# A change to a kernel

A Trainium2 kernel in Tile. Each change is traced through the code before it is run; then its result is given, and at the end why.

## The kernel

This version passes the check below. Parts that the changes do not touch are left out, as marked.

~~~python
from contextlib import ExitStack, nullcontext
import concourse.bass as bass
import concourse.tile as tile
from concourse import mybir
from concourse.masks import make_identity
from concourse._compat import with_exitstack
F32 = mybir.dt.float32
F16 = mybir.dt.float16
BF = mybir.dt.bfloat16
I32 = mybir.dt.int32
U32 = mybir.dt.uint32
AF = mybir.ActivationFunctionType
ALU = mybir.AluOpType
AX = mybir.AxisListType
PSUM = bass.MemoryType.PSUM
P = 128
NCK = 8
LB = P * NCK
NE = 14
XS = 256.0
HS = 4096.0
WS = 4096.0
class Stream:
    def __init__(self, gen, n, tc=None, boost=0):
        self.gen, self.n, self.done, self.alive = gen, float(n), 0, True
        self.tc, self.boost = tc, boost
        self.knot = (0, 0.0)
        self.off = 0.0
    def at(self):
        if self.off:
            return self.off + (1.0 - self.off) * self.done / self.n
        n0, f0 = self.knot
        if self.done < n0:
            return f0 * self.done / n0
        return f0 + (1.0 - f0) * (self.done - n0) / (self.n - n0)
    def step(self):
        try:
            with self.tc.high_priority(offset=self.boost) if self.boost else nullcontext():
                next(self.gen)
            self.done += 1
        except StopIteration:
            self.alive = False
def merge(streams):
    streams = [s for s in streams if s is not None]
    while True:
        live = [s for s in streams if s.alive]
        if not live:
            return
        min(live, key=lambda s: s.at()).step()
@with_exitstack
def mamba_moe_kernel(
    ctx: ExitStack,
    tc: tile.TileContext,
    x,
    in_w,
    conv_w,
    conv_b,
    norm_w,
    out_w,
    dt_bias,
    a_log,
    d_skip,
    router_w,
    rms_w,
    w1,
    w2,
    rms_ws,
    w1s,
    w2s,
    out,
    segs=None,
    boosts=(100, 100),
    b3=100,
    fl=0.1,
    fx=0.4,
    fn=1.0,
    ex=3,
    eh=0,
    ey=0,
    offc=0.0,
    gd=True,
    m3=True,
    mt=True,
    L0=3,
    ca=2,
    cb_=6,
    ns=36,
    xl=2,
    es=0,
    sq=True,
    sqt="ract",
    mk=False,
    sb=True,
    b9=1000,
    LL=3,
    NL=2,
    pre=(4, 6, 6),
    cs=3,
    ygb=5,
    rb=3,
    wb=10,
    off=0.5,
    spm=True,
    q0="dve",
    nd=8,
    cqp=8,
    od="pool",
    od0="sp",
):
    nc = tc.nc
    NB = x.shape[0]
    if segs is None:
        segs = [2] * ((NB - 2) // 2) + [1] * (2 - NB % 2) if NB > 2 else [1] * NB
    seg_lo = [sum(segs[:i]) for i in range(len(segs))]
    seg_end = [lo + n - 1 for lo, n in zip(seg_lo, segs)]
    seg_of = [i for i, n in enumerate(segs) for _ in range(n)]
    xf = x.rearrange("b l d -> (b l) d")
    of = out.rearrange("b l d -> (b l) d")
    def pool(name, bufs, **kw):
        return ctx.enter_context(tc.tile_pool(name=name, bufs=bufs, **kw))
    cp = pool("const", 1)
    sp = pool("work", 2)
    pp = pool("ps", 1, space=PSUM)
    def psk(name):
        return pp.tile([P, 512], F32, tag="k", name=name, bufs=4)
    def psu(name):
        return pp.tile([P, 512], F32, tag="u", name=name, bufs=1)
    def pst(name):
        return pp.tile([P, 512], F32, tag="t", name=name, bufs=1)
    def mm(o, l, r, start=True, stop=True):
        return nc.tensor.matmul(o, lhsT=l, rhs=r, start=start, stop=stop)
    class Order:
        cur = None
        group = []
        prev = []
    def table(kind, bi):
        ins = bi.ins
        if Order.cur != kind:
            Order.prev, Order.group, Order.cur = Order.group, [], kind
        info = mybir.DependencyInfo(mybir.DependencyClass.NoSync, mybir.DependencyReason.DATA)
        deps = Order.prev if not Order.group else Order.group[:1]
        for d in deps:
            tc.add_manual_dep(ins, d.name, info, reason="activation table order")
        Order.group.append(ins)
        return bi
    def silu(o, i, scale=1.0):
        return table("S", nc.scalar.activation(o, i, AF.Silu, scale=scale))
    def exp(o, i, scale=1.0):
        return table("E", nc.scalar.activation(o, i, AF.Exp, scale=scale))
    marks = {}
    def behind(key):
        return tc.issue_after(marks[key]) if key in marks else nullcontext()
    B = [dict() for _ in range(NB)]
    def load_x(b):
        xT = B[b]["xT"] = sp.tile([P, 2, 2, 4, P], F16, tag="xT", name=f"xT{b}", bufs=3)
        for h in range(2):
            first = b == 0 and h == 1
            xt = sp.tile([P, 512], F32, tag="cq" if first else "xt", name=f"xt{b}_{h}", bufs=3 if first else 1)
            nc.sync.dma_start(
                xt.rearrange("p (c d) -> p c d", d=P), xf[b * LB + h * 512 : b * LB + (h + 1) * 512, :].rearrange("(c p) d -> p c d", p=P)
            )
            x16 = sp.tile([P, 2, 512], F16, tag="yt" if first else "x16", name=f"x16_{b}_{h}", bufs=2 if first else 1)
            if b < xl:
                nc.scalar.activation(x16[:, 0, :], xt, AF.Copy, scale=XS)
                nc.vector.scalar_tensor_tensor(x16[:, 1, :], xt, XS, x16[:, 0, :], ALU.mult, ALU.subtract)
            else:
                nc.scalar.activation(xt, xt, AF.Copy, scale=XS)
                nc.scalar.copy(x16[:, 0, :], xt)
                nc.gpsimd.tensor_tensor(x16[:, 1, :], xt, x16[:, 0, :], ALU.subtract)
            marks["x"] = nc.sync.dma_start_transpose(xT[:, h].rearrange("p s c d -> p (s c) d"), x16.rearrange("p s n -> p (s n)")).ins
            yield
    wi_raw = sp.tile([P, 772], F32, tag="act", name="wi_raw", bufs=3)
# ... lines 173 to 176 left out
    ident = cp.tile([P, P], F32, name="ident")
    make_identity(nc, ident)
    cmask = sp.tile([P, P], F32, tag="cq", name="cmask", bufs=3)
    nc.gpsimd.memset(cmask, 1.0)
    nc.gpsimd.affine_select(out=cmask, in_=cmask, compare_op=ALU.is_ge, fill=0.0, base=0, pattern=[[1, P]], channel_multiplier=-1)
    tri_i = cp.tile([P, P], BF, name="tri_i")
    nc.vector.tensor_copy(tri_i, cmask)
    tri_s = cp.tile([P, P], BF, name="tri_s")
    nc.vector.tensor_tensor(tri_s, cmask, ident, ALU.subtract)
    ident_b = cp.tile([P, P], BF, name="ident_b")
    nc.vector.tensor_copy(ident_b, ident)
    if not mk:
        negm = cp.tile([P, P], BF, name="negm")
        nc.gpsimd.memset(negm, 0.0)
        nc.gpsimd.affine_select(out=negm, in_=negm, compare_op=ALU.is_ge, fill=-30000.0, base=0, pattern=[[1, P]], channel_multiplier=-1)
    one_c = cp.tile([P, 1], F32, name="one_c")
    nc.vector.memset(one_c, 1.0)
    ones = cp.tile([P, P], BF, name="ones")
    nc.vector.memset(ones, 1.0)
    sel = cp.tile([P, 2, 4, 4], BF, name="sel")
# ... lines 197 to 208 left out
    sel_e = cp.tile([P, 4, 2, P], BF, name="sel_e")
# ... lines 210 to 213 left out
    wi_s = sp.tile([P, 772], F32, tag="act", name="wi_s", bufs=3)
    nc.scalar.activation(wi_s, wi_raw, AF.Copy, scale=WS)
    wi = cp.tile([P, 2, 772], F16, name="wi")
    nc.vector.tensor_copy(wi[:, 0, :], wi_s)
    nc.vector.tensor_tensor(wi[:, 1, :], wi_s, wi[:, 0, :], ALU.subtract)
    dtb = cp.tile([P, 4], F32, name="dtb")
    nc.sync.dma_start(dtb, dt_bias.partition_broadcast(P))
    alog = cp.tile([P, 4], F32, name="alog")
    nc.sync.dma_start(alog, a_log.partition_broadcast(P))
    aneg = cp.tile([P, 4], F32, name="aneg")
    exp(aneg, alog)
    nc.vector.tensor_scalar_mul(aneg, aneg, -1.0)
    cw_raw = cp.tile([P, 4, 4], F32, name="cw_raw")
    for k in range(4):
        nc.sync.dma_start(cw_raw[:, k, :], conv_w[k].rearrange("(c p) -> p c", p=P))
    cw = cp.tile([P, 4, 4], F32, name="cw")
    nc.vector.tensor_scalar_mul(cw, cw_raw, 1.0 / (XS * WS))
    cb = cp.tile([P, 4], F32, name="cb")
    nc.sync.dma_start(cb, conv_b.rearrange("(c p) -> p c", p=P))
    drow = cp.tile([P, 4], F32, name="drow")
    nc.sync.dma_start(drow, d_skip.partition_broadcast(P))
    dvec = cp.tile([P, 2], F32, name="dvec")
    for k in range(2):
        nc.vector.tensor_copy(dvec[64 * k : 64 * k + 64, :], drow[64 * k : 64 * k + 64, k:4:2])
    nw = cp.tile([P, 2], F32, name="nw")
    nc.sync.dma_start(nw, norm_w.rearrange("(c p) -> p c", p=P))
    wo = cp.tile([P, 2, P], F32, name="wo")
# ... lines 241 to 243 left out
    wr_s = cp.tile([P, NE], F32, name="wr_s")
    nc.sync.dma_start(wr_s, router_w)
    nc.vector.tensor_scalar_mul(wr_s, wr_s, WS)
    wr = cp.tile([P, 2, NE], F16, name="wr")
    nc.vector.tensor_copy(wr[:, 0, :], wr_s)
    nc.vector.tensor_tensor(wr[:, 1, :], wr_s, wr[:, 0, :], ALU.subtract)
    rwr = cp.tile([P, NE + 2], F32, name="rwr")
    nc.sync.dma_start(rwr[:, 0:NE], rms_w.rearrange("e d -> d e"))
    nc.sync.dma_start(rwr[:, NE : NE + 2], rms_ws.rearrange("e d -> d e"))
    w1sh = cp.tile([P, 2, 2, 256], F16, name="w1sh")
    wdr = tc.dram_tile([NE * P, 512], F32, name="wdr")
    w2sh = cp.tile([P, 2, 2, P], F32, name="w2sh")
    nc.sync.dma_start(w2sh, w2s.rearrange("e (k p) d -> p e k d", p=P))
    rw4 = cp.tile([P, NE + 2], F32, name="rw4")
    nc.vector.tensor_scalar_mul(rw4, rwr, WS)
    def split_w1(src, ie, hi, lo):
        t = sp.tile([P, 256], F32, tag="yt", name=f"wp{ie}", bufs=2)
        nc.sync.dma_start(t, src)
        nc.scalar.activation(t, t, AF.Copy, scale=rw4[:, ie : ie + 1])
        nc.scalar.copy(hi, t)
        nc.gpsimd.tensor_tensor(lo, t, hi, ALU.subtract)
    def prep_stream():
        for e in range(2):
            split_w1(w1s[e], NE + e, w1sh[:, e, 0, :], w1sh[:, e, 1, :])
            yield
        for e in range(NE):
            w = sp.tile([P, 512], F32, tag="wt", name=f"we{e}", bufs=wb)
            wh = w[:, 0:256].bitcast(F16)
            split_w1(w1[e], e, wh[:, 0:256], wh[:, 256:512])
            nc.sync.dma_start(w[:, 256:512].rearrange("p (k d) -> p k d", d=P), w2[e].rearrange("(k p) d -> p k d", p=P))
            nc.sync.dma_start(wdr[e * P : (e + 1) * P, :], w)
            yield
    iota_i = cp.tile([P, NE], I32, name="iota_i")
    nc.gpsimd.iota(iota_i, pattern=[[1, NE]], base=0, channel_multiplier=0)
    iota_e = cp.tile([P, NE], F32, name="iota_e")
    nc.vector.tensor_copy(iota_e, iota_i)
    zrow = cp.tile([P, 256], F16, name="zrow")
    nc.gpsimd.memset(zrow, 0.0)
    slots = cp.tile([P, NB, 2, NCK], F32, name="slots")
    picks = cp.tile([P, NB, 2, NCK], F32, name="picks")
    gates = cp.tile([P, NB, 2, NCK], F32, name="gates")
    lall = cp.tile([P, 2, NCK, NE], F32, name="lall")
    mx8 = cp.tile([P, 2, NCK, 8], F32, name="mx8")
    magic = cp.tile([P, 16], I32, name="magic")
    nc.gpsimd.memset(magic, 0x5F3759DF)
    rtok = cp.tile([P, NCK, 32], BF, name="rtok")
    nc.gpsimd.memset(rtok, 0.0)
    xbufs, ybufs, cnts, ntls = [], [], [], []
    for i, n in enumerate(segs):
        nt = (2 * n * LB + NE * (P - 1)) // P
        xbufs.append(tc.dram_tile([nt * P, 256], F16, name=f"xbuf{i}"))
        ybufs.append(tc.dram_tile([nt * P, P], F32, name=f"ybuf{i}"))
        ntls.append(nt)
        ct = cp.tile([P, NE], F32, name=f"cnt{i}")
        nc.gpsimd.memset(ct, 0.0)
        cnts.append(ct)
    sidx = cp.tile([P, NB, 2, NCK], I32, name="sidx")
    resd = tc.dram_tile([NB * LB, P], F32, name="resd")
    def rsqrt(eng, y, a, n):
        t = sp.tile([P, 16], I32, tag="rsq_i", name="rsq_i", bufs=4)[:, 0:n]
        u = sp.tile([P, 16], F32, tag="rsq_u", name="rsq_u", bufs=4)[:, 0:n]
        nc.vector.tensor_scalar(t, a.bitcast(I32), 1, None, ALU.logical_shift_right)
        nc.vector.tensor_tensor(t, magic[:, 0:n], t, ALU.subtract)
        src = t.bitcast(F32)
        for k in range(3):
            eng.tensor_tensor(u, src, src, ALU.mult)
            eng.scalar_tensor_tensor(u, u, -0.5, a, ALU.mult, ALU.mult)
            eng.scalar_tensor_tensor(y, u, 1.5, src, ALU.add, ALU.mult)
            src = y
    tabs, scats = {}, {}
    def st1a(b):
        d = B[b]
        for _ in first_x if b == 0 else load_x(b):
            yield
        xT = d["xT"]
        if b in seg_lo:
            i = seg_lo.index(b)
            with behind("x"):
                nc.sync.dma_start(
                    xbufs[i].rearrange("(k p) d -> p k d", p=P), zrow[:, None, :].to_broadcast([P, ntls[i], 256])
                )
        yield
        pd = psk(f"pdt{b}")
        pdv = pd[:, 0:32].rearrange("p (c h) -> p c h", h=4)
        for c in range(NCK):
            for n, (i, j) in enumerate(((0, 0), (0, 1), (1, 0))):
                mm(pdv[:, c, :], xT[:, c // 4, i, c % 4, :], wi[:, j, 768:772], n == 0, n == 2)
        xd = sp.tile([P, NCK, 4], F32, tag="xd", name=f"xd{b}", bufs=2)
# ... lines 332 to 334 left out
    def soft1(b):
# ... lines 336 to 338 left out
        def t(n):
            return sp.tile(shp, F32, tag="sf_" + n, name=f"sf_{n}{b}", bufs=1)
        nab, u = t("nab"), t("u")
        nc.vector.scalar_tensor_tensor(nab, xd, -1.0, xd, ALU.mult, ALU.min)
        exp(u, nab)
        den, rec, s, s2, p = t("den"), t("rec"), t("s"), t("s2"), t("p")
# ... lines 345 to 354 left out
        dt = sp.tile(shp, F32, tag="dt", name=f"dt{b}", bufs=2)
# ... lines 356 to 360 left out
        a3 = sp.tile([P, 3, 32], BF, tag="a3", name=f"a3_{b}", bufs=2)
# ... lines 362 to 373 left out
        ewt = sp.tile([P, 2, NCK, 4], F32, tag="ewt", name=f"ewt{b}", bufs=2)
# ... lines 375 to 381 left out
        nc.vector.tensor_copy(rv[:, 1], r)
        marks["soft"] = nc.vector.tensor_tensor(rv[:, 2], r, rv[:, 1], ALU.subtract).ins
        rT = sp.tile([P, 2, P], BF, tag="rT", name=f"rT{b}", bufs=2)
        nc.sync.dma_start_transpose(rT, rtok.rearrange("p c r -> p (c r)"))
        d["rT"] = rT
    def soft2(b):
        d = B[b]
        ewt = d["ewt"]
        exp(ewt, ewt)
        if b >= ex:
            nc.vector.tensor_tensor(ewt[:, 0], ewt[:, 0], d["dt"], ALU.mult)
        d["ew"], d["et"] = ewt[:, 0], ewt[:, 1]
    def reach(b, h):
        rT = B[b]["rT"]
        eb = sp.tile([P, 2, 512], F32, tag="eb", name=f"eb{b}_{h}", bufs=2)
        for q in range(2):
            pb = psk(f"peb{b}_{h}_{q}")
            for k in range(4):
                mm(pb[:, k * P : (k + 1) * P], sel_e[:, k, q], rT[:, h, :])
            exp(eb[:, q, :], pb)
        B[b].setdefault("eb", {})[h] = eb
    def decay(b, c):
        d = B[b]
        rT = d["rT"]
        sg = psk(f"seg{b}_{c}")
        if not mk:
            mm(sg, ident_b, negm[:, None, :].to_broadcast([P, 4, P]), True, False)
        rc, k = rT[:, c // 4, :], c % 4
        mm(sg, rc, sel[:, 1, k, :, None].to_broadcast([P, 4, P]), mk, False)
        for h in range(4):
            mm(sg[:, h * P : (h + 1) * P], sel[:, 0, k, h : h + 1].to_broadcast([P, P]), rc, False, h == 3)
        dm = sp.tile([P, 4, P], F32, tag="dm", name=f"dm{b}_{c}", bufs=8)
        exp(dm.rearrange("p h i -> p (h i)"), sg)
        d.setdefault("D", {})[c] = dm
    def gate_exp(b):
        t = sp.tile([P, NCK, NE], F32, tag="gl", name=f"gl{b}", bufs=1)
        nc.vector.tensor_tensor(t, lall[:, b % 2], mx8[:, b % 2, :, 0:1].to_broadcast([P, NCK, NE]), ALU.subtract)
        exp(t, t)
        z = sp.tile([P, NCK], F32, tag="gz", name=f"gz{b}", bufs=1)
        nc.vector.tensor_reduce(z, t, AX.X, ALU.add)
        e2 = sp.tile([P, NCK], F32, tag="ge", name=f"ge{b}", bufs=1)
        nc.vector.tensor_tensor(e2, mx8[:, b % 2, :, 1], mx8[:, b % 2, :, 0], ALU.subtract)
        exp(e2, e2)
        den = sp.tile([P, NCK], F32, tag="gd", name=f"gd{b}", bufs=1)
        nc.vector.scalar_tensor_tensor(den, z, 1e-9, e2, ALU.mult, ALU.add)
        nc.vector.tensor_scalar_add(den, den, 1.0)
        nc.vector.reciprocal(gates[:, b, 0, :], den)
        nc.vector.tensor_tensor(gates[:, b, 1, :], gates[:, b, 0, :], e2, ALU.mult)
    def proj(b, h, col, name):
        xT = B[b]["xT"]
        pb = psk(name)
        for n, (i, j) in enumerate(((0, 0), (0, 1), (1, 0))):
            mm(pb, wi[:, j, col : col + P], xT[:, h, i, :, :], n == 0, n == 2)
        return pb
    def st1b(b):
        d = B[b]
        xx = [sp.tile([P, LB], F32, tag="xx", name=f"xx{b}_{q}", bufs=5) for q in range(2)]
        bc = [sp.tile([P, LB], F32, tag="bc", name=f"bc{b}_{q}", bufs=4) for q in range(2)]
        d["x"], d["bc"] = xx, bc
        for q, cv in enumerate(xx + bc):
            if b == 0 and q == 3:
                raw = sp.tile([P, 2, 512], F32, tag="eb", name=f"raw{b}_{q}", bufs=2).rearrange("p a n -> p (a n)")
            else:
                raw = sp.tile([P, LB], F32, tag="act", name=f"raw{b}_{q}", bufs=3)
# ... lines 446 to 463 left out
    def zgate(b, h):
        sz = sp.tile([P, 2, 512], F32, tag="sz", name=f"sz{b}_{h}", bufs=1)
        for q in range(2):
            silu(sz[:, q, :], proj(b, h, q * P, f"pz{b}_{h}_{q}"), scale=1.0 / (XS * WS))
        return sz
    def phase_a(b):
        for c in range(4, NCK):
            decay(b, c)
        reach(b, 1)
        if 0 <= b - 2:
            gate_exp(b - 2)
        if b + 1 < NB:
            soft1(b + 1)
    def phase_b(b):
        if b + 1 < NB:
            soft2(b + 1)
            for c in range(4):
                decay(b + 1, c)
            reach(b + 1, 0)
    def ssd(b):
        d = B[b]
        xx, bc, dt, ew, et = d["x"], d["bc"], d["dt"], d["ew"], d["et"]
        S = None
        for c in range(NCK):
# ... lines 488 to 499 left out
            tr = pp.tile([P, 4, P], F32, tag="tr", name=f"tr{b}_{c}", bufs=1)
# ... lines 501 to 504 left out
            if mk:
                cbm = sp.tile([P, P], F32, tag="cbm", name=f"cbm{b}_{c}", bufs=1)
                nc.vector.tensor_tensor(cbm, tr[:, 3, :], tri_i, ALU.mult)
            xd = sp.tile([P, 256], F32, tag="xdt", name=f"xdt{b}_{c}", bufs=2)
# ... lines 509 to 514 left out
            m = sp.tile([P, 4, P], F32, tag="mm", name=f"mm{b}_{c}", bufs=2)
            if mk:
                mi_ = nc.vector.scalar_tensor_tensor(
                    m, d["D"][c], 3e38, cbm[:, None, :].to_broadcast([P, 4, P]), ALU.min, ALU.mult
                )
            else:
                mi_ = nc.vector.tensor_tensor(m, d["D"][c], tr[:, 3:4, :].to_broadcast([P, 4, P]), ALU.mult)
            marks["dve"] = mi_.ins
            if c < NCK - 1:
                bt = sp.tile([P, P], F32, tag="bt", name=f"bt{b}_{c}", bufs=2)
                marks["act"] = nc.scalar.copy(bt, tr[:, 2, :]).ins
            yield
            py = pp.tile([P, 4, P], F32, tag="y", name=f"py{b}_{c}", bufs=1)
# ... lines 528 to 537 left out
            if c < NCK - 1:
                xs = sp.tile([P, 256], F32, tag="xs", name=f"xs{b}_{c}", bufs=2)
                if b < ex:
                    marks["pool"] = nc.gpsimd.tensor_tensor(
                        xs.rearrange("p (h k) -> p h k", h=4),
                        xd.rearrange("p (h k) -> p h k", h=4),
# ... lines 544 to 556 left out
                Sn = sp.tile([P, 256], F32, tag="S", name=f"S{b}_{c}", bufs=2)
                if c == 0:
                    nc.scalar.copy(Sn, pu[:, 0:256])
                else:
                    sd = sp.tile([P, 256], F32, tag="sd", name=f"sd{b}_{c}", bufs=1)
# ... lines 562 to 568 left out
                S = Sn
# ... lines 570 to 576 left out
    def load_r(b):
        r = B[b]["r"] = sp.tile([P, NCK, P], F32, tag="r", name=f"r{b}", bufs=rb)
        with behind("x"):
            marks["sp"] = nc.sync.dma_start(r, xf[b * LB : (b + 1) * LB, :].rearrange("(c p) d -> p c d", p=P)).ins
    def st3(b):
        d = B[b]
        g = d["x"]
        seg = seg_of[b]
        r = d["r"]
        st = sp.tile([P, NCK, 6], F32, tag="bn", name=f"bn{b}", bufs=2)
        mv = sp.tile([P, NCK, 2], F32, tag="mv", name=f"mv{b}", bufs=2)
        ssq = sp.tile([P, NCK], F32, tag="ssq", name=f"ssq{b}", bufs=2)
        if sq:
            pg = pst(f"pg{b}")
            for h in range(2):
                g2 = []
                for q in range(2):
                    t = sp.tile([P, 512], F32, tag=sqt, name=f"g2_{b}_{h}_{q}", bufs={"ract": 2, "cq": 3, "yt": 2, "act": 3}[sqt])
                    nc.scalar.activation(t, g[q][:, h * 512 : (h + 1) * 512], AF.Square)
                    g2.append(t)
                for c in range(4):
                    for q in range(2):
# ... lines 599 to 611 left out
        rs = sp.tile([P, NCK], F32, tag="rs", name=f"rs{b}", bufs=2)
# ... lines 613 to 615 left out
        for h in range(2):
# ... lines 617 to 622 left out
            for k in range(4):
                c = 4 * h + k
                nc.vector.scalar_tensor_tensor(r[:, c, :], po[:, k * P : (k + 1) * P], rs[:, c : c + 1], r[:, c, :], ALU.mult, ALU.add)
                nc.vector.bn_stats(st[:, c, :], r[:, c, :])
                marks["dve"] = nc.vector.bn_aggr(mv[:, c, :], st[:, c, :]).ins
                yield
        av = sp.tile([P, 2, NCK], F32, tag="av", name=f"av{b}", bufs=2)
# ... lines 630 to 632 left out
        ri = sp.tile([P, 2, NCK], F32, tag="ri", name=f"ri{b}", bufs=2)
        rsqrt(nc.vector, ri.rearrange("p a c -> p (a c)"), av.rearrange("p a c -> p (a c)"), 2 * NCK)
        sc = sp.tile([P, 3, NCK], F32, tag="sc", name=f"sc{b}", bufs=3)
# ... lines 636 to 640 left out
        hn16 = sp.tile([P, NCK, 2, P], F16, tag="hn16", name=f"hn16_{b}", bufs=max(segs))
        hnT = sp.tile([P, NCK, 2, P], F16, tag="hnT", name=f"hnT{b}", bufs=2)
# ... lines 643 to 654 left out
        for c in range(NCK):
            for n, (i, j) in enumerate(((0, 0), (0, 1), (1, 0))):
                mm(plv[:, c, :], hnT[:, c, i, :], wr[:, j, :], n == 0, n == 2)
        lg = lall[:, b % 2]
# ... lines 659 to 661 left out
        mi = sp.tile([P, NCK, 8], U32, tag="mi", name=f"mi{b}", bufs=2)
        for c in range(NCK):
            nc.vector.max(mx8[:, b % 2, c, :], lg[:, c, :])
            nc.vector.max_index(mi[:, c, :], mx8[:, b % 2, c, :], lg[:, c, :])
        yield
        mf = picks[:, b]
        nc.vector.tensor_copy(mf, mi[:, :, 0:2].rearrange("p c k -> p k c"))
        oh = sp.tile([P, 2, NCK, NE], BF, tag="oh", name=f"oh{b}", bufs=1)
        for k in range(2):
            nc.vector.tensor_tensor(
                oh[:, k],
                iota_e[:, None, :].to_broadcast([P, NCK, NE]),
                mf[:, k, :, None].to_broadcast([P, NCK, NE]),
                ALU.is_equal,
            )
        os_ = sp.tile([P, NCK, NE], BF, tag="os", name=f"os{b}", bufs=2)
        nc.vector.tensor_tensor(os_, oh[:, 0], oh[:, 1], ALU.add)
        pq = pst(f"pq{b}")
        n = NCK * NE
        osf = os_.rearrange("p c e -> p (c e)")
        mm(pq[:, 0:n], tri_s, osf, True, False)
        for k in range(1, NCK):
            mm(pq[:, k * NE : n], ones, osf[:, 0 : n - k * NE], False, k == NCK - 1)
        for c in range(NCK):
            mm(pq[:, n : n + NE], ones, os_[:, c, :], c == 0, c == NCK - 1)
        yield
        base = cnts[seg]
        pe = sp.tile([P, NCK, NE], F32, tag="pe", name=f"pe{b}", bufs=1)
        nc.vector.tensor_tensor(
            pe, pq[:, 0:n].rearrange("p (c e) -> p c e", e=NE), base[:, None, :].to_broadcast([P, NCK, NE]), ALU.add
        )
        nc.vector.tensor_tensor(base, base, pq[:, n : n + NE], ALU.add)
        sl = sp.tile([P, 2, NCK, NE], F32, tag="sl", name=f"sl{b}", bufs=1)
        for k in range(2):
            nc.vector.tensor_tensor(sl[:, k], oh[:, k], pe, ALU.mult)
        li = nc.vector.tensor_reduce(slots[:, b], sl, AX.X, ALU.add)
        if m3:
            marks["dve"] = li.ins
        yield
        d["hn16"] = hn16
        if b + 1 == seg_lo[seg] + segs[seg]:
            tabs[seg], tbase = seg_table(seg)
            for bb in range(seg_lo[seg], b + 1):
                li = place(bb, tbase)
            if m3:
                marks["dve"] = li.ins
            yield
            for bb in range(seg_lo[seg], b + 1):
                for c in range(NCK):
                  with behind("pool"):
                    for k in range(2):
                        sci = nc.gpsimd.indirect_dma_start(
                            out=xbufs[seg],
                            out_offset=bass.IndirectOffsetOnAxis(ap=sidx[:, bb, k, c : c + 1], axis=0),
                            in_=B[bb]["hn16"][:, c].rearrange("p s d -> p (s d)"),
                            in_offset=None,
                        )
                        tc.declare_no_dep(sci.ins, group=f"xb{seg}", reason="disjoint rows")
                        tc.add_to_no_dep_group(f"xb{seg}", sci.ins)
                        scats.setdefault(seg, []).append(sci.ins)
                    if bb == NB - 1 and sb:
                        marks["scat"] = scats[seg][-1]
                    yield
        d["sh"] = (r, hnT, sc)
    def st3b(b):
        r, hnT, sc = B[b]["sh"]
        for h in range(2):
            acts = []
            for e in range(2):
                a = sp.tile([P, 2, 512], F32, tag="act", name=f"act{b}_{h}_{e}", bufs=3)
                for k in range(2):
                    pb = psk(f"ps1_{b}_{h}_{e}_{k}")
                    for n_, (i, j) in enumerate(((0, 0), (0, 1), (1, 0))):
                        mm(pb, w1sh[:, e, j, k * P : (k + 1) * P], hnT[:, 4 * h : 4 * h + 4, i, :], n_ == 0, n_ == 2)
                    silu(a[:, k, :], pb, scale=1.0 / (HS * WS))
                    yield
                acts.append(a)
            ps = psk(f"ps2_{b}_{h}")
            for c in range(4):
                for e in range(2):
                    for k in range(2):
                        mm(ps[:, c * P : (c + 1) * P], acts[e][:, k, c * P : (c + 1) * P], w2sh[:, e, k, :], e + k == 0, e + k == 2)
                yield
            for c in range(4):
                cc = 4 * h + c
                nc.vector.scalar_tensor_tensor(r[:, cc, :], r[:, cc, :], sc[:, 2, cc : cc + 1], ps[:, c * P : (c + 1) * P], ALU.mult, ALU.add)
            nc.sync.dma_start(
                resd[b * LB + h * 512 : b * LB + (h + 1) * 512, :].rearrange("(c p) d -> p c d", p=P), r[:, 4 * h : 4 * h + 4, :]
            )
            yield
    def seg_table(i):
        nt = ntls[i]
        ci = sp.tile([P, NE], I32, tag="tb_ci", name=f"tb_ci{i}", bufs=1)
        nc.vector.tensor_scalar_add(ci, cnts[i], 127.0)
        nc.vector.tensor_scalar(ci, ci, 7, None, ALU.logical_shift_right)
        ntp = sp.tile([P, NE], F32, tag="tb_ntf", name=f"tb_ntf{i}", bufs=1)
        nc.vector.tensor_copy(ntp, ci)
        one = sp.tile([P, NE], F32, tag="tb_one", name=f"tb_one{i}", bufs=1)
        nc.vector.memset(one, 1.0)
        tcp = sp.tile([P, NE], F32, tag="tb_tcum", name=f"tb_tcum{i}", bufs=1)
        nc.vector.tensor_tensor_scan(tcp, one, ntp, 0.0, ALU.mult, ALU.add)
        tbase = sp.tile([P, NE], F32, tag="tb_base", name=f"tb_base{i}", bufs=1)
        nc.vector.tensor_tensor(tbase, tcp, ntp, ALU.subtract)
        nc.vector.tensor_scalar_mul(tbase, tbase, float(P))
        ki = sp.tile([1, nt], I32, tag="tb_ki", name=f"tb_ki{i}", bufs=1)
        nc.gpsimd.iota(ki, pattern=[[1, nt]], base=0, channel_multiplier=0)
        kf = sp.tile([1, nt], F32, tag="tb_kf", name=f"tb_kf{i}", bufs=1)
        nc.vector.tensor_copy(kf, ki)
        ge = sp.tile([1, nt, NE], BF, tag="coh", name=f"tb_ge{i}", bufs=1)
        nc.vector.tensor_tensor(
            ge, kf[:, :, None].to_broadcast([1, nt, NE]), tcp[0:1, None, :].to_broadcast([1, nt, NE]), ALU.is_ge
        )
        ek = sp.tile([1, nt], F32, tag="tb_ek", name=f"tb_ek{i}", bufs=1)
        nc.vector.tensor_reduce(ek, ge, AX.X, ALU.add)
        texp = sp.tile([1, nt], I32, tag="tb_texp", name=f"tb_texp{i}", bufs=2)
        nc.vector.tensor_scalar(ek, ek, float(NE - 1), float(P), ALU.min, ALU.mult)
        nc.vector.tensor_copy(texp, ek)
        return texp, tbase
    def place(b, tbase):
        bshape = [P, 2 * NCK, NE]
        oh = sp.tile(bshape, F32, tag="coh", name=f"coh{b}", bufs=1)
        nc.vector.tensor_tensor(
            oh,
            iota_e[:, None, :].to_broadcast(bshape),
            picks[:, b].rearrange("p k c -> p (k c)")[:, :, None].to_broadcast(bshape),
            ALU.is_equal,
        )
        nc.vector.tensor_tensor(oh, oh, tbase[:, None, :].to_broadcast(bshape), ALU.mult)
        df = sp.tile([P, 2 * NCK], F32, tag="df", name=f"df{b}", bufs=1)
        nc.vector.tensor_reduce(df, oh, AX.X, ALU.add)
        return nc.vector.tensor_tensor(
            sidx[:, b].rearrange("p k c -> p (k c)"), df, slots[:, b].rearrange("p k c -> p (k c)"), ALU.add
        )
    def tiles(i, texp):
        nt, xb, yb = ntls[i], xbufs[i], ybufs[i]
        G = 4
        starts = list(range(0, nt, G))
        pre = {}
        def stage(q):
            t0 = starts[q]
            g = min(G, nt - t0)
            if t0 % (2 * G) == 0:
                n8 = min(2 * G, nt - t0)
                with tc.issue_after(pre["last"]) if "last" in pre else nullcontext():
                    pre["r"] = nc.values_load_multi_w_load_instructions(
                        texp[0:1, t0 : t0 + n8],
                        engines=[mybir.EngineType.SP],
                        min_val=0,
                        max_val=(NE - 1) * P,
                        skip_runtime_bounds_check_because="the table is built on chip and clamped to this range",
                    )[1]
            hT = sp.tile([P, 2, G * P], F16, tag="hT", name=f"hT{i}_{t0}", bufs=2)
            with behind("sp") if spm else nullcontext():
                tr_ = nc.sync.dma_start_transpose(hT[:, :, 0 : g * P], xb[t0 * P : (t0 + g) * P, :])
            if q == 0 and q0:
                tc.add_manual_dep(
                    tr_.ins,
                    marks[q0].name,
                    mybir.DependencyInfo(mybir.DependencyClass.NoSync, mybir.DependencyReason.DATA),
                    reason="the scan's pace",
                )
            info = mybir.DependencyInfo(mybir.DependencyClass.Sync, mybir.DependencyReason.DATA)
            for sci in scats[i]:
                tc.add_manual_dep(tr_.ins, sci.name, info, reason="reads the scattered rows")
            ws = []
            with tc.issue_after(tr_.ins):
                for k in range(g):
                    w = sp.tile([P, 512], F32, tag="wt", name=f"wt{i}_{t0}_{k}", bufs=wb)
                    ld = nc.sync.dma_start(w, wdr[bass.ds(pre["r"][(t0 + k) % (2 * G)], P), :])
                    ws.append(w)
            pre["last"] = ld.ins
            y = sp.tile([P, G, P], F32, tag="yt", name=f"yt{i}_{t0}", bufs=2)
            pre[q] = (g, hT, ws, y)
        def first(q, t):
            g, hT, ws, _ = pre[q]
            t0 = starts[q]
            p1 = psk(f"p1_{i}_{t0}_{t}")
            m = min(2, g - t)
            for k in range(m):
                wh = ws[t + k][:, 0:256].bitcast(F16)
                for h in range(2):
                    for n, (a, j) in enumerate(((0, 0), (0, 1), (1, 0))):
                        mm(
                            p1[:, (2 * k + h) * P : (2 * k + h + 1) * P],
# ... lines 846 to 850 left out
            a = sp.tile([P, 4, P], F32, tag="ract", name=f"ra{i}_{t0}_{t}", bufs=2)
            silu(a[:, 0 : 2 * m].rearrange("p k n -> p (k n)"), p1[:, 0 : 2 * m * P], scale=1.0 / (HS * WS))
            return a
        def second(q, t, a):
            g, _, ws, y = pre[q]
            t0 = starts[q]
            tt = t0 + t
            p2 = psk(f"p2_{i}_{tt}")
            m = min(2, g - t)
            for k in range(m):
                w2t = ws[t + k][:, 256:512]
                for h in range(2):
                    mm(p2[:, k * P : (k + 1) * P], a[:, 2 * k + h, :], w2t[:, h * P : (h + 1) * P], h == 0, h == 1)
            yi = nc.scalar.copy(y[:, t : t + m, :].rearrange("p k d -> p (k d)"), p2[:, 0 : m * P])
            if mt:
                marks["act"] = yi.ins
            if t + 2 >= g:
                nc.scalar.dma_start(yb[t0 * P : (t0 + g) * P, :].rearrange("(k p) d -> p k d", p=P), y[:, 0:g, :])
        stage(0)
        prev = None
        for q, t0 in enumerate(starts):
            for t in range(0, pre[q][0], 2):
                a = first(q, t)
                yield
                if prev is not None:
                    second(*prev)
                prev = (q, t, a)
                if t == 0:
                    if q + 1 < len(starts):
                        stage(q + 1)
                yield
        second(*prev)
        yield
    def combs(i, _):
        yb = ybufs[i]
        todo = []
        def gather(b, c):
            late = Order.step >= NB
            yg = sp.tile([P, 2, P], F32, tag="dm" if late else "yg", name=f"yg{b}_{c}", bufs=8 if late else ygb)
            for j in range(2):
              with behind("scat" if "scat" in marks else "pool"):
                nc.gpsimd.indirect_dma_start(
                    out=yg[:, j, :], out_offset=None, in_=yb, in_offset=bass.IndirectOffsetOnAxis(ap=sidx[:, b, j, c : c + 1], axis=0)
                )
            return yg
        def add(b, c, yg, q, st, mv):
            k = c % 4
            with behind("dve"):
                for j in range(2):
                    nc.vector.scalar_tensor_tensor(q[:, k, :], yg[:, j, :], gates[:, b, j, c : c + 1], q[:, k, :], ALU.mult, ALU.add)
                nc.vector.bn_stats(st[:, k, :], q[:, k, :])
                nc.vector.bn_aggr(mv[:, k, :], st[:, k, :])
        def scales(b, h, mv):
            sc = sp.tile([P, 3, 4], F32, tag="csc", name=f"csc{b}_{h}", bufs=2)
            with behind("dve"):
                nc.vector.tensor_scalar_add(sc[:, 0, :], mv[:, :, 1], 1e-5)
                rsqrt(nc.vector, sc[:, 1, :], sc[:, 0, :], 4)
                nc.vector.scalar_tensor_tensor(sc[:, 2, :], mv[:, :, 0], -1.0, sc[:, 1, :], ALU.mult, ALU.mult)
            return sc
        def norm(b, h, q, sc):
            tok = slice(b * LB + h * 512, b * LB + (h + 1) * 512)
            late = Order.step >= nd
            with behind("dve") if late else behind("act"):
                for k in range(4):
                    if late:
                        nc.vector.tensor_scalar(
                            q[:, k, :], q[:, k, :], sc[:, 1, k : k + 1], sc[:, 2, k : k + 1], ALU.mult, ALU.add
                        )
                    else:
                        nc.scalar.activation(q[:, k, :], q[:, k, :], AF.Identity, bias=sc[:, 2, k : k + 1], scale=sc[:, 1, k : k + 1])
            if b == NB - 1:
                late = False
            eng = {"act": nc.scalar, "sp": nc.sync, "pool": nc.gpsimd}[od if late else od0]
            with behind({"act": "act", "sp": "none", "pool": "pool"}[od if late else od0]):
                eng.dma_start(of[tok, :].rearrange("(c p) d -> p c d", p=P), q)
        pend = {}
        n = 0
        for b in range(seg_lo[i], seg_lo[i] + segs[i]):
            for c in range(NCK):
                h = c // 4
                if c % 4 == 0:
                    late = Order.step >= NB
                    q = sp.tile([P, 4, P], F32, tag="bc" if late else "cq", name=f"cq{b}_{h}", bufs=4 if late else 3)
                    with behind("scat" if "scat" in marks else "pool"):
                        (nc.gpsimd if Order.step >= cqp else nc.sync).dma_start(
                            q, resd[b * LB + h * 512 : b * LB + (h + 1) * 512, :].rearrange("(c p) d -> p c d", p=P)
                        )
                    st = sp.tile([P, 4, 6], F32, tag="cbn", name=f"cbn{b}_{h}", bufs=2)
                    mv = sp.tile([P, 4, 2], F32, tag="cmv", name=f"cmv{b}_{h}", bufs=2)
                yg = gather(b, c)
                LAG = LL if Order.step >= NB else L0
                pend.setdefault(n + LAG, []).append((add, (b, c, yg, q, st, mv)))
                if c % 4 == 3:
                    pend.setdefault(n + LAG, []).append((scales, (b, h, mv)))
                    pend.setdefault(n + LAG + NL, []).append((norm, (b, h, q)))
                for f, a in pend.pop(n, []):
                    r_ = f(*a, *((sc,) if f is norm else ()))
                    if f is scales:
                        sc = r_
                n += 1
                yield
        while pend:
            for f, a in pend.pop(n, []):
                r_ = f(*a, *((sc,) if f is norm else ()))
                if f is scales:
                    sc = r_
            n += 1
            yield
    def S_(f, b, n, boost=0):
        return Stream(f(b), n, tc, boost) if 0 <= b < NB else None
    arr = [lo + n + 1 for lo, n in zip(seg_lo, segs)] + [NB + 2, NB + 3]
    work = {}
    for i, n in enumerate(segs):
        work.setdefault(arr[i], []).append((tiles, i, 2 * (-(-ntls[i] // 2)) + 1, arr[i + 1]))
        work.setdefault(arr[i + 1], []).append((combs, i, NCK * n + max(L0, LL) + NL + 1, arr[i + 2]))
    back = []
    N3 = 18 if sq else 20
    prep = prep_stream()
    def run(gen, n):
        for _ in range(n):
            if next(gen, gen) is gen:
                return
            yield
    for s in range(-2, NB + 3):
        Order.step = s
        if 0 <= s - 1 < NB:
            load_r(s - 1)
        if s == -1:
            soft1(0)
        if NB + (1 if gd else 0) <= s < NB + 2:
            if gd and NB > 1:
                gate_exp(s - 3)
            gate_exp(s - 2)
        st3s = S_(st3, s - 1, N3 + (0 if s - 1 not in seg_end else NCK * segs[seg_of[s - 1]]), b3 if s == NB else boosts[1])
        if st3s is not None:
            st3s.knot = (N3, (fl if s == NB else fx) if s - 1 in seg_end else fn)
            if st3s.n == N3:
                st3s.n = N3 + 0.001
        streams = [S_(ssd, s, ns, boosts[0]), S_(st1b, s + 1, 24), S_(st1a, s + 2, 5), st3s, S_(st3b, s - 2, 18, b9 if s == NB + 1 else 0)]
        if -1 <= s < len(pre) - 1:
            streams.append(Stream(run(prep, pre[s + 1]), pre[s + 1]))
        back += [[f(i, tabs[i]), left, end, "t", off] if f is tiles else [f(i, tabs[i]), left, end, "c"] for f, i, left, end in work.get(s, [])]
        for p in back:
            n = -(-p[1] // (p[2] - s))
            p[1] -= n
            streams.append(Stream(run(p[0], n), n))
            if len(p) == 5:
                streams[-1].off = p.pop()
            if s == NB and p[3] == "c":
                streams[-1].off = offc
        if s == -1:
            first = streams[1].gen
            for _ in range(24):
                next(first)
            if NB > 1:
                for _ in streams[2].gen:
                    pass
            phase_b(-1)
            for _ in first:
                pass
            streams = streams[3:]
        merge(streams)
        back = [p for p in back if p[1] > 0]
_INS = [
    "L0_attn_x",
    "L0_attn_in_proj_w",
    "L0_attn_conv_w",
    "L0_attn_conv_b",
    "L0_attn_norm_w",
    "L0_attn_out_proj_w",
    "L0_attn_dt_bias",
    "L0_attn_A_log",
    "L0_attn_D",
    "L0_ffn_router_w",
    "L0_ffn_rms_w",
    "L0_ffn_w1",
    "L0_ffn_w2",
    "L0_ffn_rms_w_s",
    "L0_ffn_w1_s",
    "L0_ffn_w2_s",
]
def kernel(**inputs):
    import numpy as np
    import concourse.bacc as bacc
    from concourse.bass_utils import run_bass_kernel_spmd
    nc = bacc.Bacc("TRN2", target_bir_lowering=False, num_devices=1)
    arrays, args = {}, []
    for name in _INS:
        a = np.ascontiguousarray(inputs[name])
        arrays[f"in_{name}_dram"] = a
        args.append(nc.dram_tensor(f"in_{name}_dram", a.shape, mybir.dt.from_np(a.dtype), kind="ExternalInput").ap())
    shape = inputs["L0_attn_x"].shape
    args.append(nc.dram_tensor("out_0_dram", shape, F32, kind="ExternalOutput").ap())
    with tile.TileContext(nc) as tc:
        mamba_moe_kernel(tc, *args)
    r = run_bass_kernel_spmd(nc, [arrays], core_ids=[0])
    return r.results[0]["out_0_dram"]
~~~

## The check

Each version is built for the chip and then run in the instruction-level simulator with its race detector on. The run must end, and the outputs must be finite and agree with the reference within bounds. A version can fail by a data race, a semaphore race, a deadlock, NaN or inf, wrong values, a read of memory that it has not written, or a refusal by the build. The simulator fills memory that was never written with NaN and refuses most reads of bytes that still belong to an earlier tile. Tile gives a tile its slot at its first write; tiles of one tag take their slots in the order in which the code first writes them, while other ready work may be reordered; a deadlock over slots is found when the kernel is built.

## Change 1, to the kernel above

~~~diff
--- before.py
+++ after.py
@@ -21,18 +21,11 @@
 HS = 4096.0
 WS = 4096.0
 class Stream:
-    def __init__(self, gen, n, tc=None, boost=0):
+    def __init__(self, gen, n, tc=None, boost=0, lo=0.0, hi=1.0):
         self.gen, self.n, self.done, self.alive = gen, float(n), 0, True
-        self.tc, self.boost = tc, boost
-        self.knot = (0, 0.0)
-        self.off = 0.0
+        self.tc, self.boost, self.lo, self.hi = tc, boost, lo, hi
     def at(self):
-        if self.off:
-            return self.off + (1.0 - self.off) * self.done / self.n
-        n0, f0 = self.knot
-        if self.done < n0:
-            return f0 * self.done / n0
-        return f0 + (1.0 - f0) * (self.done - n0) / (self.n - n0)
+        return self.lo + (self.hi - self.lo) * self.done / self.n
     def step(self):
         try:
             with self.tc.high_priority(offset=self.boost) if self.boost else nullcontext():
@@ -69,15 +62,14 @@
     w2s,
     out,
     segs=None,
-    boosts=(100, 100),
+    boosts=(0, 100),
     b3=100,
-    fl=0.1,
-    fx=0.4,
-    fn=1.0,
+    fl=.5,
+    fx=0.5,
+    fn=.85,
     ex=3,
     eh=0,
     ey=0,
-    offc=0.0,
     gd=True,
     m3=True,
     mt=True,
@@ -85,21 +77,27 @@
     ca=2,
     cb_=6,
     ns=36,
-    xl=2,
+    xl=9,
     es=0,
-    sq=True,
+    sq=False,
     sqt="ract",
     mk=False,
     sb=True,
-    b9=1000,
-    LL=3,
+    b9=0,
+    LL=5,
     NL=2,
     pre=(4, 6, 6),
     cs=3,
     ygb=5,
     rb=3,
     wb=10,
-    off=0.5,
+    t0=1.55,
+    t1=0.27,
+    tw=0.7,
+    c0=0.0,
+    cwid=0.3,
+    tl=None,
+    cl=None,
     spm=True,
     q0="dve",
     nd=8,
@@ -700,7 +698,8 @@
         yield
         d["hn16"] = hn16
         if b + 1 == seg_lo[seg] + segs[seg]:
-            tabs[seg], tbase = seg_table(seg)
+            tabs[seg] = seg_table(seg)
+            tbase = tabs[seg][1]
             for bb in range(seg_lo[seg], b + 1):
                 li = place(bb, tbase)
             if m3:
@@ -719,9 +718,9 @@
                         tc.declare_no_dep(sci.ins, group=f"xb{seg}", reason="disjoint rows")
                         tc.add_to_no_dep_group(f"xb{seg}", sci.ins)
                         scats.setdefault(seg, []).append(sci.ins)
-                    if bb == NB - 1 and sb:
-                        marks["scat"] = scats[seg][-1]
-                    yield
+            if b == NB - 1 and sb:
+                marks["scat"] = scats[seg][-1]
+            yield
         d["sh"] = (r, hnT, sc)
     def st3b(b):
         r, hnT, sc = B[b]["sh"]
@@ -792,7 +791,9 @@
         return nc.vector.tensor_tensor(
             sidx[:, b].rearrange("p k c -> p (k c)"), df, slots[:, b].rearrange("p k c -> p (k c)"), ALU.add
         )
-    def tiles(i, texp):
+    def tiles(i):
+        texp = tabs[i][0]
+        assert len(scats[i]) == 2 * NCK * segs[i]
         nt, xb, yb = ntls[i], xbufs[i], ybufs[i]
         G = 4
         starts = list(range(0, nt, G))
@@ -881,7 +882,7 @@
                 yield
         second(*prev)
         yield
-    def combs(i, _):
+    def combs(i):
         yb = ybufs[i]
         todo = []
         def gather(b, c):
@@ -956,14 +957,16 @@
                     sc = r_
             n += 1
             yield
-    def S_(f, b, n, boost=0):
-        return Stream(f(b), n, tc, boost) if 0 <= b < NB else None
-    arr = [lo + n + 1 for lo, n in zip(seg_lo, segs)] + [NB + 2, NB + 3]
-    work = {}
-    for i, n in enumerate(segs):
-        work.setdefault(arr[i], []).append((tiles, i, 2 * (-(-ntls[i] // 2)) + 1, arr[i + 1]))
-        work.setdefault(arr[i + 1], []).append((combs, i, NCK * n + max(L0, LL) + NL + 1, arr[i + 2]))
-    back = []
+    def S_(f, b, n, boost=0, lo=0.0, hi=1.0):
+        return Stream(f(b), n, tc, boost, lo, hi) if 0 <= b < NB else None
+    last = [lo + n - 1 for lo, n in zip(seg_lo, segs)]
+    if tl is None:
+        tl = [e + t0 + t1 * n for e, n in zip(last, segs)]
+        tl = [(a, min(a + tw * n, b)) for a, b, n in zip(tl, tl[1:] + [NB + 3], segs)]
+    if cl is None:
+        cl = [(b + c0, b + c0 + cwid * n) for (a, b), n in zip(tl, segs)]
+    back = [[tiles(i), 2 * (-(-nt // 2)) + 1, 0, *tl[i]] for i, nt in enumerate(ntls)]
+    back += [[combs(i), NCK * n + max(L0, LL) + NL + 1, 0, *cl[i]] for i, n in enumerate(segs)]
     N3 = 18 if sq else 20
     prep = prep_stream()
     def run(gen, n):
@@ -971,7 +974,9 @@
             if next(gen, gen) is gen:
                 return
             yield
-    for s in range(-2, NB + 3):
+    s = -3
+    while s < NB or any(p[2] < p[1] for p in back):
+        s += 1
         Order.step = s
         if 0 <= s - 1 < NB:
             load_r(s - 1)
@@ -981,23 +986,15 @@
             if gd and NB > 1:
                 gate_exp(s - 3)
             gate_exp(s - 2)
-        st3s = S_(st3, s - 1, N3 + (0 if s - 1 not in seg_end else NCK * segs[seg_of[s - 1]]), b3 if s == NB else boosts[1])
-        if st3s is not None:
-            st3s.knot = (N3, (fl if s == NB else fx) if s - 1 in seg_end else fn)
-            if st3s.n == N3:
-                st3s.n = N3 + 0.001
-        streams = [S_(ssd, s, ns, boosts[0]), S_(st1b, s + 1, 24), S_(st1a, s + 2, 5), st3s, S_(st3b, s - 2, 18, b9 if s == NB + 1 else 0)]
+        streams = [S_(ssd, s, ns, boosts[0]), S_(st1b, s + 1, 24), S_(st1a, s + 2, 5), S_(st3, s - 1, N3, b3 if s == NB else boosts[1], 0.0, fl if s == NB else fx if s - 1 in seg_end else fn), S_(st3b, s - 2, 18, b9 if s == NB + 1 else 0)]
         if -1 <= s < len(pre) - 1:
             streams.append(Stream(run(prep, pre[s + 1]), pre[s + 1]))
-        back += [[f(i, tabs[i]), left, end, "t", off] if f is tiles else [f(i, tabs[i]), left, end, "c"] for f, i, left, end in work.get(s, [])]
         for p in back:
-            n = -(-p[1] // (p[2] - s))
-            p[1] -= n
-            streams.append(Stream(run(p[0], n), n))
-            if len(p) == 5:
-                streams[-1].off = p.pop()
-            if s == NB and p[3] == "c":
-                streams[-1].off = offc
+            gen, n, done, lo, hi = p
+            if hi > s and lo < s + 1:
+                k = min(n, -int(-n * (min(hi, s + 1.0) - lo) // (hi - lo))) - done
+                streams.append(Stream(run(gen, k), k, lo=max(lo, s) - s, hi=min(hi, s + 1.0) - s))
+                p[2] += k
         if s == -1:
             first = streams[1].gen
             for _ in range(24):
@@ -1010,7 +1007,6 @@
                 pass
             streams = streams[3:]
         merge(streams)
-        back = [p for p in back if p[1] > 0]
 _INS = [
     "L0_attn_x",
     "L0_attn_in_proj_w",
~~~

### Trace

1. Diff by hunk.
- `Stream` swaps `knot`/`off` for a linear window `lo..hi`.
- Defaults change: `boosts`, `fl`, `fx`, `fn`, `xl=9`, `sq=False`, `b9=0`, `LL=5`. New names are `t0,t1,tw,c0,cwid,tl,cl`.
- `st3` keeps `tabs[seg]` as a pair. The scatters lose their inner yields and `marks["scat"]` is set once.
- `tiles(i)` reads `tabs[i][0]` and asserts on `scats[i]`. `combs(i)` loses an argument.
- `arr`/`work` become fractional windows `tl`, `cl`; `back` holds every generator from the start.
- The main loop becomes a `while`, with `k` steps per window.
- Touched by order only, among others: `xbuf`, `ybuf`, `resd` in DRAM, `gates`, `sidx`, and tags `wt,hT,yt,cq,bc,dm,yg`.

2. Numbers. NB is not printed. For even NB > 2, `segs` ends in two ones; NB = 8 is taken, giving `[2,2,2,1,1]` with `last` = 1,3,5,6,7.
Starts of `tl` are e+1.55+0.27n: 3.09, 5.09, 7.09, 7.82, 8.82. The windows are (3.09,4.49), (5.09,6.49), (7.09,7.82), (7.82,8.52), (8.82,9.52).
`cl` is (4.49,5.09), (6.49,7.09), (7.82,8.42), (8.52,8.82), (9.52,9.82).

3. Do the windows run every step, and can `k` be 0, which would divide by zero in `at`? nt is 45 for n=2 and 29 for n=1. `tiles` makes 47 or 31 steps; `combs` gets 24 or 16.
Tiles 0: s=3 gives ceil(47·0.91/1.4)=31, s=4 gives 16. Tiles 3: s=7 gives 8, s=8 gives 23. Combs 0: 21 then 3. Combs 2: 8 then 16. The last window is capped by `min(n, ...)`, so float rounding cannot overshoot, and no `k` here is 0.
For nt=45 there are 23 pairs, 46 yields plus the final one: 47, so the last `second(*prev)` runs.

4. Is the assert in `tiles` met? For n=2 the window opens in step e+2, after `st3(e)` in step e+1 has run out. For n=1 it opens at 0.82 of step e+1 itself.
`st3` there has `hi` = 0.5 over N3=20; the printed tail adds about two yields, giving roughly 0.55. The scatters are therefore all traced before 0.82, and `scats[3]` has 2·8·1=16 entries. Some of `st3` is left out, so its exact yield count is not visible; N3 is the constant kept for `sq=False`.

5. Tiles to combs: is `ybuf` written before the gathers? `cl` starts at the end of `tl`. Tiles 3's last step starts below 8.52 and combs 3 starts at 8.52. In an exact tie `min` takes the earlier list entry, which is the tiles stream. Traced order then gives Tile the dependency.

6. Slots. Tiles 2 ends at 7.82 and tiles 3 starts there, so `wt` (10) and `hT` (2) are handed over in sequence.
Combs 2 ends at 8.42, before combs 3 at 8.52; late `q` uses `bc` (4) and `yg` uses `dm` (8), after the last `ssd` in step 7. The printed lines show no crossed first writes.
Change of LAG inside combs 2: n=0..7 use 3 and n=8..15 use 5. Scales fall at n=6, 10, 16, 20 and norms at 8, 12, 18, 22. Each norm follows its own scales, within 24 steps.

7. Does `add` find its `gates`? It reads `gates[:, b, j, c : c + 1]`, written only in `gate_exp(b)` among the printed lines. Its callers are `phase_a(b)`, with `gate_exp(b - 2)`, and the top of the loop under `NB + (1 if gd else 0) <= s < NB + 2`.
`phase_a` is tied to a batch below 8 because it calls `decay(b, c)`, so it reaches `gate_exp(5)` at most. With `gd=True` the loop condition holds only for s=9, which gives `gate_exp(6)` and `gate_exp(7)`.

8. Combs 3 handles b=6, all 16 steps in s=8 (8.52 to 8.82). LAG is `LL`=5, so `add(6,0,...)` is traced at n=5 and the last add at n=12.
All eight adds read `gates[:,6,:,:]` a whole loop step before `gate_exp(6)` is traced in s=9. Tile sees the later write only as a write after a read, so it keeps this order.
The bytes lie in the `const` pool, one allocation with no earlier owner among the printed lines, never written: they hold NaN. In the old schedule combs 3 stood at `arr[4]`=9, after the `gate_exp` calls of the same step, so this order is new.

9. Does `resd` arrive in time? `st3b(6)` also runs in s=8 over 0..1 with n=18. Each half takes 4+4+1=9 steps. The half 0 write is traced in the 9th step, picked at 8/18=0.444, before 0.52. The half 1 write is in the 18th step, picked at 17/18=0.944.
Combs 3 traces the load of half 1 at n=8: 0.52+0.30·8/16=0.67. That is before the write, so the DMA takes DRAM that no instruction has yet filled. The same happens to batch 7 in s=9 with combs 4.
Combs 2 escapes: its batch 5 starts at n=8, in step 8, after `st3b(5)` ended in step 7.

10. Consequence. `nc.vector.scalar_tensor_tensor(q[:, k, :], yg[:, j, :], gates[...], q[:, k, :], ALU.mult, ALU.add)` takes for batch 6 a per-partition scalar that nothing has written and whose bytes hold NaN. The load of half 1 of `q` also finds NaN in `resd`.

11. Dependence on NB. For NB=4, combs 1 runs in (4.52,4.82), s=4=NB, and the gates come at s=5; for NB=2 likewise at s=2 against 3. Every such even NB meets it.

12. The other new settings. `xl=9` sends every batch down the already present `b < xl` branch, with VectorE writing fp16 to SBUF. `sq=False` takes a branch partly left out, on which nothing is claimed.

13. Weighing. The misplaced reads are fixed by the traced order on every schedule. They are ordered against their later writers, so no race is expected, and no printed line has the build object. The bytes belong to no earlier tile, so they hold the simulator's fill, NaN, when read in the first adds of batch 6. The forecast is NaN on the way to the output; a report of a read of unwritten memory is the nearest alternative.

Verdict before the run: it produces NaN or inf (chance of passing: 4 in 100).

### Result

The version produced NaN or inf.

~~~text
NonfiniteError: resd_201 has 65536 nan elements, 100%
~~~

## Trying a fix

Step 9 found this fault: 65536 is 512 rows of 128, one half of a batch in `resd`, and 100% NaN means that nothing had written it. The `cl` windows let `combs` trace the load before `st3b`; a floor of `e + 3` also covers the `gates` order of steps 7 and 8.

~~~diff
--- before.py
+++ after.py
@@ -965,5 +965,5 @@
         tl = [(a, min(a + tw * n, b)) for a, b, n in zip(tl, tl[1:] + [NB + 3], segs)]
     if cl is None:
-        cl = [(b + c0, b + c0 + cwid * n) for (a, b), n in zip(tl, segs)]
+        cl = [(max(b + c0, e + 3), max(b + c0, e + 3) + cwid * n) for (a, b), n, e in zip(tl, segs, last)]
     back = [[tiles(i), 2 * (-(-nt // 2)) + 1, 0, *tl[i]] for i, nt in enumerate(ntls)]
     back += [[combs(i), NCK * n + max(L0, LL) + NL + 1, 0, *cl[i]] for i, n in enumerate(segs)]
~~~

`st3b(e)` is fully traced in step e+2, so a window from e+3 finds both halves written. With NB = 8 the last windows become (8, 8.6), (9, 9.3) and (10, 10.3); `gate_exp(6)` and `gate_exp(7)` are called at the top of step 9, before either reader. The `while` runs on until the counts are spent. Tags `bc` and `dm` stay in sequence. What remains is the partly unprinted `sq=False` branch and values there; that risk looks modest. Chance of passing: 86 in 100.

The patched version passed the check.

The run confirms that the `e + 3` floor removes the fault; the patched version was not run on a chip. The floor cures the order, but for combs 2 it gives more than needed: that window moves from 7.82 to 8, although batch 5 was not read before step 8. This gives up that overlap and the one in steps 8 and 9. A `cl` passed by a caller still skips the floor.

## Why change 1 failed

Tile orders a read only behind writes traced before it. A store traced later becomes a write after a read, and where nothing was written before, as in `resd` here, the load finds the simulator's fill and is refused for its nan elements.

In the passing kernel, with NB taken as 8 as in step 2, `arr[i + 1]` put combs 3 in step 9 and combs 4 in step 10, each after its `st3b` step. A chip (not run) would be harmed: the program itself loads `resd` before the residual is stored, so stale DRAM bytes would enter the output.

The trace in hindsight. The forecast was right. Step 9 reached the reported cause.

Step 9 is false in "Combs 3 traces the load of half 1 at n=8: 0.52+0.30·8/16=0.67": combs 3 has one batch, so half 1 starts at n = 4, position 0.595. That is still before 0.944.

Step 13 looked for the NaN first "in the first adds of batch 6". Those adds do read unwritten `gates`, but the message reports the `resd` load, which for half 1 at n = 4 is traced before the first add at n = 5.

The second fault, `gates` in steps 7 and 8, follows from the code but no message shows it. The patched version lacks it: `gate_exp(6)` and `gate_exp(7)` come at the top of s = 9, before combs at 9 and 10.

Steps 4 and 12 touch left-out lines of `st3`, and step 7 rests on callers of `phase_a` that are left out.

To carry over. When a change moves a consumer generator to fractional windows in a merged trace, compute for every segment, the shortest and last ones above all, the position of each read, in DRAM or on chip, against the position of the write it needs, since Tile makes a read wait only for writes traced before it.
